# A change to a kernel

A Trainium2 kernel in Tile for eight cores. Each change is traced through the code before it is run; then its result is given, and at the end why.

## The inputs

From the reference program:

~~~python
kernel_name = 'mk_vit_tower_cls_d1_tok_img512_r4_650008'
~~~

The reference program's inputs, by name, type and shape, before any split over the cores:

~~~text
x: bfloat16 [64, 3, 224, 224]
cls_tok: bfloat16 [1, 1, 128]
L0_tok_W_main: bfloat16 [64, 768]
L0_tok_b_main: bfloat16 [64]
L0_tok_W_sx: bfloat16 [16, 768]
L0_tok_b_sx: bfloat16 [16]
L0_tok_W_sy: bfloat16 [16, 768]
L0_tok_b_sy: bfloat16 [16]
L0_tok_ln_g: bfloat16 [128]
L0_tok_ln_b: bfloat16 [128]
L0_attn_w_qkv: bfloat16 [384, 128]
L0_attn_w_proj: bfloat16 [128, 128]
L0_attn_b_proj: bfloat16 [128]
L0_ffn_router_w: bfloat16 [64, 128]
L0_ffn_bias: bfloat16 [64]
L0_ffn_shared_w_gate: bfloat16 [2, 64, 128]
L0_ffn_shared_w_up: bfloat16 [2, 64, 128]
L0_ffn_shared_w_down: bfloat16 [2, 128, 64]
L0_ffn_w_gate: bfloat16 [64, 64, 128]
L0_ffn_w_up: bfloat16 [64, 64, 128]
L0_ffn_w_down: bfloat16 [64, 128, 64]
~~~

## The kernel

This version passes the check below.

~~~python
import numpy as np
import ml_dtypes
import concourse.bass as bass
from concourse import mybir
BF = mybir.dt.bfloat16
F16 = mybir.dt.float16
F32 = mybir.dt.float32
AF = mybir.ActivationFunctionType
ALU = mybir.AluOpType
AX = mybir.AxisListType
PSUM = bass.MemoryType.PSUM
T = 394
S = 197
CAP = 2364.0
ZBIG = 1e18
TANH = (3,)
START = (0.0, 8.0, 16.0, 24.0)
WLOW = (8.0, 24.0)
SLOTS = (12, 26, 40, 54)
EVAC_ACT = ((0, 0), (1, 0), (2, 0), (3, 0))
SQ1_ACT = (0, 1)
SQ2_ACT = (0, 1)
SQ3_ACT = (0, 1, 2, 3)
GB_ACT = (0, 1, 2)
LAG = 5
OUT_LAG = 5
STEP = {(0, 16): 1.0, (1, 16): 1.0, (2, 16): 1.0, (3, 16): 1.0, (2, 29): -1, (3, 23): 0.5, (2, 1): -0.5, (0, 2): -1, (1, 2): -1, (2, 2): -1, (3, 2): -1}
KIND = {(1, 3): 'L', (1, 4): 'H', (1, 5): 'L', (0, 15): 'H', (0, 16): 'H', (0, 17): 'L', (0, 18): 'H', (0, 19): 'H', (0, 20): 'L', (0, 21): 'H', (0, 22): 'H', (0, 23): 'L', (0, 24): 'H', (0, 25): 'H', (0, 26): 'L', (0, 27): 'H', (0, 28): 'H', (0, 29): 'L', (0, 30): 'H', (0, 31): 'H', (0, 1): 'H', (0, 2): 'H', (0, 3): 'H', (0, 4): 'H', (0, 5): 'H', (0, 6): 'H', (0, 7): 'H'}
WARM = (4096, 1280, 2560)
GROUP = [list(range(8))]
TS = (0, 98, 197, 295)
RS = (0, 98, 197, 295)
def input_shard_spec():
    return {}
def _consts():
    I = np.eye(128, dtype=np.float32)
    C = I - 1.0 / 128
    M = [C.copy()] + [np.zeros((128, 128), np.float32) for _ in range(4)]
    for o in range(16):
        M[1][80 + o] = C[64 + o]
        M[2][64 + o] = C[80 + o]
        M[3][112 + o] = C[96 + o]
        M[4][96 + o] = C[112 + o]
    sel = np.zeros((128, 128), np.float32)
    for r in range(128):
        sel[r // 2, r] = 1.0
    cn = np.zeros((128, 2), np.float32)
    cn[0:98, 0] = 1.0
    cn[0:99, 1] = 1.0
    R = np.zeros((128, 128), np.float32)
    R[:80, :80] = I[:80, :80]
    R[64:80, 80:96] = np.eye(16)
    R[96:112, 96:112] = np.eye(16)
    R[96:112, 112:128] = np.eye(16)
    M.append(R @ C)
    h = np.concatenate(M + [I, sel, cn], 1).astype(np.float16)
    ones = np.full((128, 128), 1.0 / 128, np.float32)
    b = np.concatenate([I, ones, np.ones((128, 32), np.float32)], 1).astype(ml_dtypes.bfloat16)
    f = np.zeros((128, 4), np.float32)
    f[:, 0] = 1e-5
    f[16::32, 1] = 1.0
    w = np.zeros((8, 8), np.float16)
    for p in range(8):
        w[p, :p] = 1.0
    return h, b, f, w
def kernel(tc, ins, outs):
    nc = tc.nc
    out = outs[0]
    with (
        tc.tile_pool(name="dp", bufs=1, space=bass.MemoryType.DRAM) as dp,
        tc.tile_pool(name="cst", bufs=1) as cst,
        tc.tile_pool(name="img", bufs=2) as img,
        tc.tile_pool(name="wk", bufs=4) as wk,
        tc.tile_pool(name="st", bufs=4) as st,
        tc.tile_pool(name="moe", bufs=3) as mo,
        tc.tile_pool(name="a2p", bufs=8) as a2p,
        tc.tile_pool(name="xp", bufs=3) as xp,
        tc.tile_pool(name="pep", bufs=3) as pep,
        tc.tile_pool(name="pgu", bufs=2, space=PSUM) as pgu,
        tc.tile_pool(name="pfr", bufs=4, space=PSUM) as pfr,
    ):
        _body(tc, nc, ins, out, dp, cst, img, wk, st, mo, a2p, xp, pep, pgu, pfr)
def _body(tc, nc, ins, out, dp, cst, img, wk, st, mo, a2p, xp, pep, pgu, pfr):
    V, A, P, G = nc.vector, nc.scalar, nc.tensor, nc.gpsimd
    pid = nc.sync.partition_id()
    def D(name):
        return ins[name][:]
    ch, cb, cf, cw = _consts()
    h_sb = cst.tile([128, 1026], F16, name="h_sb")
    b_sb = cst.tile([128, 288], BF, name="b_sb")
    f_sb = cst.tile([128, 4], F32, name="f_sb")
    wp_sb = cst.tile([8, 2], F16, name="wp_sb")
    wn = cst.tile([128, 2048], BF, name="wn")
    V.memset(wn[64:128, 0:768], 0.0)
    V.memset(wn[:, 768:1024], 0.0)
    V.memset(wn[:, 1792:2048], 0.0)
    xt = {}
    def load_x(q):
        t = xp.tile([128, 14, 224], BF, name=f"xt{q}", tag="xt")
        for i in range(2):
            for c in range(3):
                src = ins["x"][bass.ds(pid * 2 + (16 * q + i), 1), c, :, :]
                nc.sync.dma_start(
                    out=t[64 * i + 16 * c : 64 * i + 16 * c + 16],
                    in_=src.rearrange("o (ph py) x -> py (o ph) x", py=16),
                )
        xt[q] = t
    f2 = "o c y x -> o (c y x)"
    nc.sync.dma_start(out=wn[64:80, 0:768], in_=D("L0_tok_W_sx"))
    sy = D("L0_tok_W_sy").rearrange("o (c y) -> o c y", c=3)
    wn3 = wn[:, 0:768].rearrange("o (c y) -> o c y", c=3)
    nc.sync.dma_start(out=wn3[96:112, :, 128:256], in_=sy[:, :, 0:128])
    A.dma_start(out=wn[0:64, 0:768], in_=D("L0_tok_W_main").rearrange(f2) if len(ins["L0_tok_W_main"].shape) == 4 else D("L0_tok_W_main"))
    A.dma_start(out=wn3[112:128, :, 0:128], in_=sy[:, :, 128:256])
    A.dma_start(out=b_sb[:], in_=nc.inline_tensor(cb, name="cb")[:])
    load_x(0)
    G.dma_start(out=f_sb[:], in_=nc.inline_tensor(cf, name="cf")[:])
    A.preload_act_table_set("natural_log_exp_and_others")
    cwd = nc.inline_tensor(cw, name="cw")
    V.memset(wp_sb[:, 1:2], 1.0)
    M = [h_sb[:, 128 * k : 128 * k + 128] for k in range(6)]
    id16, sel = h_sb[:, 768:896], h_sb[0:64, 896:1024]
    idb, onesD, ones32 = b_sb[:, 0:128], b_sb[:, 128:256], b_sb[:, 256:288]
    epsc, onec = f_sb[:, 0:1], f_sb[:, 1:2]
    vec = cst.tile([128, 8], BF, name="vec")
    vecf = cst.tile([128, 8], F32, name="vecf")
    def col(ap):
        return ap.unsqueeze(1)
    V.memset(vec[:], 0.0)
    G.dma_start(out=vec[0:64, 0:1], in_=col(D("L0_tok_b_main")))
    G.dma_start(out=vec[64:80, 0:1], in_=col(D("L0_tok_b_sx")))
    G.dma_start(out=vec[96:112, 0:1], in_=col(D("L0_tok_b_sy")))
    G.dma_start(out=vec[:, 1:2], in_=col(D("L0_tok_ln_g")))
    G.dma_start(out=vec[:, 2:3], in_=col(D("L0_tok_ln_b")))
    G.dma_start(out=vec[:, 3:4], in_=col(D("L0_attn_b_proj")))
    G.dma_start(out=vec[:, 4:5], in_=D("cls_tok").rearrange("a b d -> d (a b)"))
    G.tensor_copy(out=vecf[:], in_=vec[:])
    G.dma_start(out=h_sb[:], in_=nc.inline_tensor(ch, name="ch")[:])
    qkv_n = cst.tile([128, 3, 128], BF, name="qkv_n")
    G.dma_start(out=qkv_n[:], in_=D("L0_attn_w_qkv").rearrange("(t o) d -> o t d", t=3))
    pr_n = cst.tile([128, 128], BF, name="pr_n")
    G.dma_start(out=pr_n[:], in_=D("L0_attn_w_proj"))
    rw_n = cst.tile([64, 128], BF, name="rw_n")
    G.dma_start(out=rw_n[:], in_=D("L0_ffn_router_w"))
    rb = cst.tile([100, 64], BF, name="rb")
    G.dma_start(out=rb[:], in_=D("L0_ffn_bias").partition_broadcast(100))
    load_x(1)
    load_x(2)
    load_x(3)
    wn3g = cst.tile([128, 2, 4, 128], BF, name="wn3g")
    wn3d = cst.tile([128, 64, 8], BF, name="wn3d")
    for t, n in enumerate(("gate", "up")):
        src = D("L0_ffn_w_" + n).rearrange("e (c h k) d -> c e h k d", c=8, h=2)[bass.ds(pid, 1)]
        for h_ in range(2):
            nc.sync.dma_start(out=wn3g[h_::2, t].rearrange("e k d -> e (k d)"), in_=src[:, :, h_].rearrange("o e k d -> (o e) (k d)"))
    nc.sync.dma_start(out=wn3d[:], in_=D("L0_ffn_w_down").rearrange("e d (c f) -> c d e f", c=8)[bass.ds(pid, 1)].rearrange("o d e f -> (o d) e f"))
    sh_n = cst.tile([128, 3, 128], BF, name="sh_n")
    for t, n in enumerate(("gate", "up")):
        nc.sync.dma_start(out=sh_n[:, t], in_=D("L0_ffn_shared_w_" + n).rearrange("e f d -> (e f) d"))
    nc.sync.dma_start(out=sh_n[:, 2].rearrange("d (e f) -> d e f", e=2), in_=D("L0_ffn_shared_w_down").rearrange("e d f -> d e f"))
    nc.sync.dma_start(out=wp_sb[:, 0:1], in_=cwd[bass.ds(pid, 1), :].rearrange("o r -> r o"))
    bc = cst.tile([128, 1], F32, name="bc")
    vec16 = cst.tile([128, 1], F16, name="vec16")
    G.tensor_copy(out=vec16[:], in_=vec[:, 0:1])
    def bank(dt=F32):
        return pfr.tile([128, 512 if dt == F32 else 1024], dt, name="pb", tag="pb")
    def bank2():
        return pgu.tile([128, 2, 512], F32, name="p2", tag="p2")
    wz = cst.tile([128, 256], BF, name="wz")
    V.memset(wz[:], 0.0)
    def warm(pb, cols):
        while cols > 0:
            n = min(cols, 256)
            P.matmul(pb[:, 0:n], wz[:, 0:128], wz[:, 0:n], start=True, stop=True)
            cols -= n
    wt = cst.tile([128, 16, 128], BF, name="wt")
    V.memset(wt[:], 0.0)
    warm(bank(), WARM[0])
    wtp = [bank(BF), bank(BF)]
    V.tensor_copy(out=wn[:, 1024:1792], in_=wn[:, 0:768])
    wnv = wn[:].rearrange("o (y x) -> o y x", x=16)
    for px in range(16):
        P.transpose(wtp[px // 8][:, 128 * (px % 8) : 128 * (px % 8) + 128], wnv[:, :, px], idb)
    for k in range(2):
        v = wtp[k][:].rearrange("p (x o) -> p x o", o=128)
        V.tensor_copy(out=wt[:, 8 * k : 8 * k + 8, 0:64], in_=v[:, :, 0:64])
        A.copy(out=wt[:, 8 * k : 8 * k + 8, 96:128], in_=v[:, :, 96:128])
        if k == 0:
            A.copy(out=wt[:, 8:16, 64:80], in_=v[:, :, 64:80])
        else:
            A.copy(out=wt[:, 0:8, 80:96], in_=v[:, :, 64:80])
    pb = bank()
    warm(pb, WARM[1])
    P.matmul(pb[:, 0:1], M[5], vec16[:], start=True, stop=True)
    V.tensor_copy(out=bc[:], in_=pb[:, 0:1])
    wq = cst.tile([128, 128], BF, name="wq")
    wkz = cst.tile([128, 2, 4, 2, 16], BF, name="wkz")
    wv = cst.tile([128, 128], BF, name="wv")
    wpr = cst.tile([128, 128], BF, name="wpr")
    rwT = cst.tile([128, 64], BF, name="rwT")
    rbf = cst.tile([100, 64], F32, name="rbf")
    G.memset(wkz[:], 0.0)
    def attn_weights():
        pb = bank(BF)
        for t in range(3):
            P.transpose(pb[:, 128 * t : 128 * t + 128], qkv_n[:, t, :], idb)
        P.transpose(pb[:, 384:512], pr_n[:], idb)
        P.transpose(pb[:, 512:576], rw_n[:], idb[0:64, 0:64])
        V.tensor_copy(out=wq[:], in_=pb[:, 0:128])
        kv4 = pb[:, 128:256].rearrange("o (j r d) -> o j r d", j=4, r=2)
        for r in range(2):
            V.tensor_copy(out=wkz[:, r, :, r], in_=kv4[:, :, r])
        A.copy(out=wv[:], in_=pb[:, 256:384])
        A.copy(out=wpr[:], in_=pb[:, 384:512])
        V.tensor_copy(out=rwT[:], in_=pb[:, 512:576])
        G.tensor_copy(out=rbf[:], in_=rb[:])
    wmy = cst.tile([128, 12, 128], BF, name="wmy")
    wall = cst.tile([128, 8, 12, 128], BF, name="wall")
    wsh = cst.tile([128, 3, 128], BF, name="wsh")
    def moe_weights():
        pa, pb = bank(BF), bank(BF)
        for t in range(2):
            for k in range(4):
                P.transpose(pa[:, 128 * (4 * t + k) : 128 * (4 * t + k) + 128], wn3g[:, t, k, :], idb)
        wdf = wn3d[:].rearrange("d e f -> d (e f)")
        for k in range(4):
            P.transpose(pb[:, 128 * k : 128 * k + 128], wdf[:, k::4], idb)
        for k in range(3):
            P.transpose(pb[:, 512 + 128 * k : 640 + 128 * k], sh_n[:, k, :], idb)
        V.tensor_copy(out=wmy[:, 0:8].rearrange("p b c -> p (b c)"), in_=pa[:])
        A.copy(out=wmy[:, 8:12].rearrange("p b c -> p (b c)"), in_=pb[:, 0:512])
        V.tensor_copy(out=wsh[:, 0:2].rearrange("p b c -> p (b c)"), in_=pb[:, 512:768])
        V.tensor_scalar(out=wsh[:, 2], in0=pb[:, 768:896], scalar1=0.5, scalar2=None, op0=ALU.mult)
        wf = wall[:].rearrange("p r b c -> p r (b c)")
        with tc.collective(replica_groups=GROUP, shared_outs=[wf], sems=1) as cc:
            (recv,) = cc.sems
            inc = cc.remote_dma_broadcast_einops(wf, wmy[:].rearrange("p b c -> p (b c)"), remote_sem=recv, repeat="R p f -> S p R f")
            cc.wait_inc(recv, inc, acquire=[wf])
    KP = 456
    qk = [cst.tile([128, 3, KP], F16, name=f"qk_{i}") for i in range(4)]
    v17 = [cst.tile([128, 4, 8, 17], F16, name=f"v17_{i}") for i in range(4)]
    hns = [cst.tile([128, KP], F16, name=f"hn_{i}") for i in range(4)]
    for i in range(4):
        G.memset(qk[i][:, :, T:KP], 0.0)
        G.memset(hns[i][:, T:KP], 0.0)
        G.memset(v17[i][:, :, :, 16:17], 1.0)
    ztot = cst.tile([128, 4, 2, 2, 16], F32, name="ztot")
    zer = cst.tile([64, T], F16, name="zer")
    G.memset(zer[:], 0.0)
    onesr = h_sb[0:100, 1024:1026]
    allc = [cst.tile([8, 64], F16, name=f"allc{q}") for q in range(4)]
    KT = ((0, 128), (128, 69))
    def rstd_of(sq, n):
        pv = bank()
        P.matmul(pv[:, 0:n], onesD, sq, start=True, stop=True)
        ln = img.tile([128, T], F32, name="ln", tag="ln")
        A.activation(out=ln[:, 0:n], in_=pv[:, 0:n], func=AF.Ln, bias=epsc)
        rs = wk.tile([128, T], F16, name="rs", tag="rs")
        A.activation(out=rs[:, 0:n], in_=ln[:, 0:n], func=AF.Exp, scale=-0.5)
        return rs
    def center(src, dt, act=False):
        pc = bank()
        P.matmul(pc[:, 0:T], M[0], src, start=True, stop=True)
        hc = (wk if dt == F16 else img).tile([128, T], dt, name="hc", tag="hc" if dt == F16 else "hc32")
        V.tensor_copy(out=hc[:], in_=pc[:, 0:T])
        sq = wk.tile([128, T], BF, name="sq", tag="sq")
        if act:
            A.activation(out=sq[:], in_=pc[:, 0:T], func=AF.Square)
        else:
            V.tensor_tensor(out=sq[:], in0=hc[:], in1=hc[:], op=ALU.mult)
        return hc, sq
    onec2 = b_sb[:, 256:257]
    qkd = dp.tile([128, 3, T + 2], F16, name="qkd")
    vd = dp.tile([2, 8, S, 16], F16, name="vd")
    tmq = cst.tile([128, 16], F16, name="tmq")
    tms = cst.tile([128, S], F32, name="tms")
    tmw = cst.tile([128, 100], F32, name="tmw")
    tmz = cst.tile([128, 2], F32, name="tmz")
    tmo = cst.tile([128, 16], F32, name="tmo")
    ebase = cst.tile([128, 2], F32, name="ebase")
    G.memset(ebase[:, 0:1], float(np.exp(0.25)))
    G.memset(ebase[:, 1:2], -1.0)
    def pool_max(o, a, b):
        G.tensor_tensor(out=o, in0=a, in1=b, op=ALU.subtract)
        G.tensor_scalar(out=o, in0=o, scalar1=0.0, scalar2=None, op0=ALU.max)
        G.tensor_tensor(out=o, in0=o, in1=b, op=ALU.add)
    def pool_add(o, a, b):
        G.tensor_tensor(out=o, in0=a, in1=b, op=ALU.add)
    def fold(src, n, f):
        f(tmw[0:n, 0:98], src[0:n, 0:98], src[0:n, 98:196])
        f(tmw[0:n, 0:1], tmw[0:n, 0:1], src[0:n, 196:197])
        for w, e in ((49, 98), (25, 49), (13, 25), (7, 13), (4, 7), (2, 4), (1, 2)):
            f(tmw[0:n, 0 : e - w], tmw[0:n, 0 : e - w], tmw[0:n, w:e])
    def true_max(q, pes, ot, flag):
        fv = nc.values_load(flag[0:1, 0:1], engines=[mybir.EngineType.Pool], min_val=0, max_val=128)
        with tc.If(fv > 0, preferred_fallthrough_block=False):
            G.dma_start(out=qkd[:], in_=qk[q][:, :, 0 : T + 2])
            for i in range(2):
                for kt, (k0, n) in enumerate(KT):
                    G.dma_start(out=vd[i, :, k0 : k0 + n].rearrange("h s d -> s h d"), in_=v17[q][0:n, 2 * i + kt, :, 0:16])
            prod = pes[0][:].rearrange("p a h s -> p (a h s)")[:, 0:3152].bitcast(F32)
            kv = pes[1][:].rearrange("p a h s -> p (a h s)")[:, 0:3152].bitcast(F16)
            for i in range(2):
                for qt in range(2):
                    n = 128
                    c0 = S * i + 70 * qt
                    for h_ in range(8):
                        G.dma_start(out=tmq[0:n], in_=qkd[16 * h_ : 16 * h_ + 16, 0, c0 : c0 + n].rearrange("c s -> s c"))
                        G.dma_start(out=kv.rearrange("p (d s) -> p d s", s=S), in_=qkd[16 * h_ : 16 * h_ + 16, 1 + h_ % 2, S * i : S * i + S].partition_broadcast(128))
                        kd = kv.rearrange("p (d s) -> p d s", s=S)
                        for u in range(2):
                            pr = prod.rearrange("p (d s) -> p d s", s=S)
                            G.tensor_tensor(out=pr[0:n], in0=tmq[0:n, 8 * u : 8 * u + 8].unsqueeze(2).to_broadcast([n, 8, S]), in1=kd[0:n, 8 * u : 8 * u + 8], op=ALU.mult)
                            for w in (4, 2, 1):
                                G.tensor_tensor(out=pr[0:n, 0:w], in0=pr[0:n, 0:w], in1=pr[0:n, w : 2 * w], op=ALU.add)
                            if u == 0:
                                G.tensor_copy(out=tms[0:n], in_=pr[0:n, 0])
                            else:
                                G.tensor_tensor(out=tms[0:n], in0=tms[0:n], in1=pr[0:n, 0], op=ALU.add)
                        fold(tms, n, pool_max)
                        G.tensor_tensor(out=tms[0:n], in0=tms[0:n], in1=tmw[0:n, 0:1].to_broadcast([n, S]), op=ALU.subtract)
                        G.tensor_tensor(out=tms[0:n], in0=ebase[0:n, 0:1].to_broadcast([n, S]), in1=tms[0:n], op=ALU.pow)
                        fold(tms, n, pool_add)
                        G.tensor_tensor(out=tmz[0:n, 0:1], in0=tmw[0:n, 0:1], in1=ebase[0:n, 1:2], op=ALU.pow)
                        G.dma_start(out=kv.rearrange("p (s d) -> p s d", d=16), in_=vd[i, h_].partition_broadcast(128))
                        vs = kv.rearrange("p (s d) -> p s d", d=16)
                        m = 98
                        pr = prod[:, 0 : 16 * m].rearrange("p (s d) -> p s d", d=16)
                        for u, s0 in enumerate((0, 98)):
                            G.tensor_tensor(out=pr[0:n], in0=tms[0:n, s0 : s0 + m].unsqueeze(2).to_broadcast([n, m, 16]), in1=vs[0:n, s0 : s0 + m], op=ALU.mult)
                            for w, e in ((49, 98), (25, 49), (13, 25), (7, 13), (4, 7), (2, 4), (1, 2)):
                                G.tensor_tensor(out=pr[0:n, 0 : e - w], in0=pr[0:n, 0 : e - w], in1=pr[0:n, w:e], op=ALU.add)
                            if u == 0:
                                G.tensor_copy(out=tmo[0:n], in_=pr[0:n, 0])
                            else:
                                G.tensor_tensor(out=tmo[0:n], in0=tmo[0:n], in1=pr[0:n, 0], op=ALU.add)
                        G.tensor_tensor(out=pr[0:n, 0], in0=tms[0:n, S - 1 : S].to_broadcast([n, 16]), in1=vs[0:n, S - 1], op=ALU.mult)
                        G.tensor_tensor(out=tmo[0:n], in0=tmo[0:n], in1=pr[0:n, 0], op=ALU.add)
                        G.tensor_tensor(out=ot[0:n, i, qt, h_], in0=tmo[0:n], in1=tmz[0:n, 0:1].to_broadcast([n, 16]), op=ALU.mult)
    res = {}
    scored = [0]
    def front(q):
        x = xt[q]
        pf = [bank(), bank()]
        for px in range(16):
            if px in (4, 8, 12):
                yield 0.9
            for i in range(2):
                P.matmul(
                    pf[i][:, 0:196].rearrange("p (a b) -> p a b", a=14),
                    wt[64 * i : 64 * i + 48, px, :],
                    x[64 * i : 64 * i + 48, :, px::16],
                    start=px == 0,
                    stop=px == 15,
                    tile_position=(64 * i, 0),
                )
        fs = wk.tile([128, 2, 14, 14], F16, name="fs", tag="fs")
        for i in range(2):
            V.tensor_copy(out=fs[:, i].rearrange("p a b -> p (a b)"), in_=pf[i][:, 0:196])
        yield 0.9
        pt = bank()
        ptv = pt[:, 0:392].rearrange("p (i a b) -> p i a b", i=2, a=14)
        for i in range(2):
            P.matmul(ptv[:, i], M[0], fs[:, i], start=True, stop=False)
            P.matmul(ptv[:, i, :, 0:13], M[1], fs[:, i, :, 1:14], start=False, stop=False)
            P.matmul(ptv[:, i, :, 1:14], M[2], fs[:, i, :, 0:13], start=False, stop=False)
            P.matmul(ptv[:, i, 0:13, :], M[3], fs[:, i, 1:14, :], start=False, stop=False)
            P.matmul(ptv[:, i, 1:14, :], M[4], fs[:, i, 0:13, :], start=False, stop=True)
            if i == 0:
                yield 0.9
        t0 = wk.tile([128, 392], F16, name="t0", tag="t0")
        V.tensor_scalar(out=t0[:], in0=pt[:, 0:392], scalar1=bc[:], scalar2=None, op0=ALU.add)
        sq = wk.tile([128, T], BF, name="sq", tag="sq")
        if q in SQ1_ACT:
            A.activation(out=sq[:, 0:392], in_=pt[:, 0:392], func=AF.Square, bias=bc[:])
        else:
            V.tensor_tensor(out=sq[:, 0:392], in0=t0[:], in1=t0[:], op=ALU.mult)
        yield 3.1
        rs = rstd_of(sq[:, 0:392], 392)
        t1 = wk.tile([128, 2, 196], F16, name="t1", tag="t1")
        V.tensor_tensor(out=t1[:].rearrange("p i n -> p (i n)"), in0=t0[:], in1=rs[:, 0:392], op=ALU.mult)
        h = wk.tile([128, 2, S], F16, name="h", tag="h")
        V.tensor_scalar(out=h[:, :, 1:S], in0=t1[:], scalar1=vecf[:, 1:2], scalar2=vecf[:, 2:3], op0=ALU.mult, op1=ALU.add)
        A.copy(out=h[:, :, 0], in_=vecf[:, 4:5].to_broadcast([128, 2]))
        hf = h[:].rearrange("p i n -> p (i n)")
        yield 2.3
        hn = hns[q]
        hc, sq = center(hf, F16, q in SQ2_ACT)
        yield 2.3
        rs = rstd_of(sq[:], T)
        V.tensor_tensor(out=hn[:, 0:T], in0=hc[:], in1=rs[:], op=ALU.mult)
        yield 2.2
        for t, w in enumerate((wq[:], wkz[:, 0], wkz[:, 1])):
            pa = bank()
            P.matmul(pa[:, 0:T], w if t == 0 else w.rearrange("p j a d -> p (j a d)"), hn[:, 0:T], start=True, stop=True)
            if (q, t) in EVAC_ACT:
                A.copy(out=qk[q][:, t, 0:T], in_=pa[:, 0:T])
            else:
                V.tensor_copy(out=qk[q][:, t, 0:T], in_=pa[:, 0:T])
        pb = bank()
        for c in range(4):
            o = S * (c // 2) + 128 * (c % 2)
            P.matmul(pb[:, 128 * c : 128 * c + 128], hn[:, o : o + 128], wv[:], start=True, stop=True)
        V.tensor_copy(out=v17[q][:, :, :, 0:16], in_=pb[:].rearrange("p (c h d) -> p c h d", c=4, d=16))
        yield 2.8
        ot = wk.tile([128, 2, 2, 8, 16], F16, name="ot", tag="ot")
        pes = [None, None]
        def scores(i, kt):
            k0, n = KT[kt]
            if kt == 0:
                pes[i] = pep.tile([128, 2, 8, 198], BF, name="pe", tag="pe")
            pe = pes[i]
            for jj in range(2):
                ps = bank2()
                for r in range(2):
                    for b in range(2):
                        j = 2 * jj + b
                        rw = slice(32 * j, 32 * j + 32)
                        P.matmul(ps[:, b, 198 * r : 198 * r + 198], qk[q][rw, 1 + r, S * i + k0 : S * i + k0 + 128], qk[q][rw, 0, S * i : S * i + 198], start=True, stop=True, tile_position=(32 * j, 0))
                A.activation(out=pe[0:n, kt, 4 * jj : 4 * jj + 4].rearrange("p (b r) s -> p b (r s)", b=2), in_=ps[0:n, :, 0:396], func=AF.Exp, scale=0.25)
        def outer(i):
            pe = pes[i]
            po = bank()
            for h_ in range(8):
                for qt in range(2):
                    o0 = 136 * qt + 17 * h_
                    for kt, (k0, n) in enumerate(KT):
                        P.matmul(po[:, o0 : o0 + 17], pe[0:n, kt, h_, 70 * qt : 70 * qt + 128], v17[q][0:n, 2 * i + kt, h_, :], start=kt == 0, stop=kt == 1)
            pov = po[:, 0:272].rearrange("p (c d) -> p c d", d=17)
            rz = ztot[:, q, 1, i]
            V.tensor_copy(out=ztot[:, q, 0, i], in_=pov[:, :, 16])
            V.reciprocal(out=rz, in_=ztot[:, q, 0, i])
            V.tensor_tensor(out=ot[:, i].rearrange("p t h d -> p (t h) d"), in0=pov[:, :, 0:16], in1=rz.unsqueeze(2).to_broadcast([128, 16, 16]), op=ALU.mult)
        scores(0, 0)
        yield 1.5
        scores(0, 1)
        yield 1.5
        scores(1, 0)
        yield 0.8
        outer(0)
        yield 0.8
        scores(1, 1)
        scored[0] += 2
        yield 2.0
        outer(1)
        big = wk.tile([128, 64], BF, name="big", tag="big")
        V.tensor_scalar(out=big[:], in0=ztot[:, q].rearrange("p a i c -> p (a i c)"), scalar1=ZBIG, scalar2=None, op0=ALU.is_gt)
        yield 0.8
        pz = bank()
        P.matmul(pz[0:1, 0:64], onec2, big[:], start=True, stop=True)
        flag = wk.tile([1, 1], mybir.dt.int32, name="flag", tag="flag")
        V.tensor_reduce(out=flag[:], in_=pz[0:1, 0:64], axis=AX.X, op=ALU.max)
        true_max(q, pes, ot, flag)
        yield 1.2
        pq = bank(F16)
        for i in range(2):
            for qt in (1, 0):
                c = 198 * i + 70 * qt
                P.transpose(pq[:, c : c + 128], ot[:, i, qt].rearrange("p h d -> p (h d)"), id16)
        o16 = wk.tile([128, 2, S], F16, name="o16", tag="o16")
        A.copy(out=o16[:], in_=pq[:, 0:396].rearrange("p (i s) -> p i s", i=2)[:, :, 0:S])
        yield 1.2
        pp = bank()
        P.matmul(pp[:, 0:T], wpr[:], o16[:].rearrange("p i s -> p (i s)"), start=True, stop=True)
        h2 = st.tile([128, T], F16, name="h2", tag="h2")
        V.scalar_tensor_tensor(out=h2[:], in0=pp[:, 0:T], scalar=vecf[:, 3:4], in1=hf, op0=ALU.add, op1=ALU.add)
        yield 1.0
        y = st.tile([128, T + 2], F16, name="y", tag="y")
        V.memset(y[:, T : T + 2], 0.0)
        hc, sq = center(h2[:], F32, q in SQ3_ACT)
        yield (2.3, "V3")
        rs = rstd_of(sq[:], T)
        V.tensor_tensor(out=y[:, 0:T], in0=hc[:], in1=rs[:], op=ALU.mult)
        res[f"y{q}"] = y
        res[f"h{q}"] = h2
        gB = st.tile([128, T], BF, name="gB", tag="gB")
        res[f"g{q}"] = gB
        yield 2.3
        pr = bank()
        for t in range(4):
            P.matmul(pr[0:100, 64 * t : 64 * t + 64], y[:, RS[t] : RS[t] + 100], rwT[:], start=True, stop=True)
        lg = wk.tile([100, 4, 64], F32, name="lg", tag="lg")
        V.tensor_tensor(out=lg[:], in0=pr[0:100, 0:256].rearrange("p (t e) -> p t e", t=4), in1=rbf[:].unsqueeze(1).to_broadcast([100, 4, 64]), op=ALU.add)
        m8 = wk.tile([100, 4, 8], F32, name="m8", tag="m8")
        for t in range(4):
            V.max(out=m8[:, t], in_=lg[:, t])
        gm = wk.tile([100, 2, 4, 64], F16, name="gm", tag="gm")
        em = wk.tile([100, 4, 64], F32, name="em", tag="em")
        V.tensor_tensor(out=gm[:, 1], in0=lg[:], in1=m8[:, :, 5:6].to_broadcast([100, 4, 64]), op=ALU.is_ge)
        yield 1.5 if q == 0 else 4.0
        pc = bank()
        for t in range(4):
            P.matmul(pc[0:1, 0:64], onesr[:, t % 2 : t % 2 + 1], gm[:, 1, t], start=t == 0, stop=t == 3)
        cnt = wk.tile([1, 64], F16, name="cnt", tag="cnt")
        V.tensor_copy(out=cnt[:], in_=pc[0:1, 0:64])
        with tc.collective(replica_groups=GROUP, shared_outs=[allc[q][:]], sems=1) as cc:
            (recv,) = cc.sems
            inc = cc.remote_dma_broadcast_einops(allc[q][:], cnt[:], remote_sem=recv, repeat="R p f -> S (R p) f")
            cc.wait_inc(recv, inc, acquire=[allc[q][:]])
        yield 2.0 if q in TANH else (2.0, "X")
        V.tensor_tensor(out=em[:], in0=lg[:], in1=m8[:, :, 0:1].to_broadcast([100, 4, 64]), op=ALU.subtract)
        if q in TANH:
            A.activation(out=em[:], in_=em[:], func=AF.Tanh, scale=0.5)
            V.tensor_scalar(out=lg[:], in0=em[:], scalar1=-1.0, scalar2=1.0, op0=ALU.mult, op1=ALU.add)
            V.reciprocal(out=lg[:], in_=lg[:])
            V.scalar_tensor_tensor(out=em[:], in0=em[:], scalar=1.0, in1=lg[:], op0=ALU.add, op1=ALU.mult)
        else:
            A.activation(out=em[:], in_=em[:], func=AF.Exp)
        den = wk.tile([100, 3, 4], F32, name="den", tag="den")
        V.tensor_reduce(out=den[:, 0], in_=em[:], axis=AX.X, op=ALU.add)
        V.tensor_tensor(out=em[:], in0=em[:], in1=gm[:, 1], op=ALU.mult)
        V.tensor_reduce(out=den[:, 1], in_=em[:], axis=AX.X, op=ALU.add)
        V.scalar_tensor_tensor(out=den[:, 1], in0=den[:, 0], scalar=1e-9, in1=den[:, 1], op0=ALU.mult, op1=ALU.add)
        V.reciprocal(out=den[:, 2], in_=den[:, 1])
        V.tensor_tensor(out=gm[:, 0], in0=em[:], in1=den[:, 2].unsqueeze(2).to_broadcast([100, 4, 64]), op=ALU.mult)
        yield 3.0 if q == 0 else 5.0
        pg = bank(F16)
        pgv = pg[0:64, 0:800].rearrange("p (s i n) -> p s i n", s=2, i=2)
        for s in (1, 0):
            for t in range(4):
                n = 98 + 2 * (t % 2)
                P.transpose(pgv[:, s, t // 2, 98 * (t % 2) : 98 * (t % 2) + n], gm[0:n, s, t, :], id16[0:n, 0:n])
        rk = img.tile([64, T], F32, name="rk", tag="rk")
        V.tensor_tensor_scan(out=rk[:, 0:S], data0=pgv[:, 1, 0, 0:S], data1=zer[:, 0:S], initial=0.0, op0=ALU.add, op1=ALU.add)
        V.tensor_tensor_scan(out=rk[:, S:T], data0=pgv[:, 1, 1, 0:S], data1=zer[:, 0:S], initial=rk[:, S - 1 : S], op0=ALU.add, op1=ALU.add)
        yield 2.0 if q == 0 else 4.0
        po = bank()
        for p in range(q + 1):
            P.matmul(po[0:64, 0:1], allc[p][:], wp_sb[:, 0:1] if p == q else wp_sb[:, 1:2], start=p == 0, stop=p == q)
        lim = wk.tile([64, 1], F32, name="lim", tag="lim")
        V.tensor_scalar(out=lim[:], in0=po[0:64, 0:1], scalar1=-1.0, scalar2=CAP, op0=ALU.mult, op1=ALU.add)
        gk = wk.tile([64, T], F16, name="gk", tag="gk")
        V.scalar_tensor_tensor(out=gk[:].rearrange("p (i n) -> p i n", i=2), in0=rk[:].rearrange("p (i n) -> p i n", i=2), scalar=lim[:], in1=pgv[:, 0, :, 0:S], op0=ALU.is_le, op1=ALU.mult)
        yield 1.0 if q == 0 else 4.0
        pgb = bank()
        P.matmul(pgb[:, 0:T], sel, gk[:], start=True, stop=True)
        (A.copy if q in GB_ACT else V.tensor_copy)(out=gB[:], in_=pgb[:, 0:T])
    obuf = cst.tile([99, 4, 4, 128], BF, name="obuf")
    ogat = [cst.tile([128, 8, 512], BF, name=f"ogat{i}") for i in range(2)]
    accs = {}
    def moe_up(q, k):
        if q == 0 and k == 3:
            accs[0] = bank()
            warm(accs[0], WARM[2])
        y, gB = res[f"y{q}"], res[f"g{q}"]
        ws = [wsh[:, t] for t in range(3)] if k == 0 else [wall[:, (k - 1) // 4, 4 * t + (k - 1) % 4] for t in range(3)]
        if k % 3 < 2:
            p2 = bank2()
            pG, pU = p2[:, 0], p2[:, 1]
        else:
            pG, pU = bank(), bank()
        P.matmul(pG[:, 0:T], ws[0], y[:, 0:T], start=True, stop=True)
        P.matmul(pU[:, 0:T], ws[1], y[:, 0:T], start=True, stop=True)
        s = mo.tile([128, T], BF, name="s", tag="s")
        A.activation(out=s[:], in_=pG[:, 0:T], func=AF.Silu)
        kind = KIND.get((q, k), "HL"[(k + 1) % 2])
        if kind in "HC":
            u = mo.tile([128, T], BF, name="u", tag="u")
            A.copy(out=u[:], in_=pU[:, 0:T])
            uin = u[:]
        else:
            uin = pU[:, 0:T]
        a1 = (a2p if k == 0 else mo).tile([128, T], BF, name="a1", tag="a2" if k == 0 else "a1")
        V.tensor_tensor(out=a1[:], in0=s[:], in1=uin, op=ALU.mult)
        a2 = a1
        if k > 0:
            a2 = a2p.tile([128, T], BF, name="a2", tag="a2")
            e = V if kind in "HD" or (q == 3 and k > 27) else G
            e.tensor_tensor(out=a2[:], in0=a1[:], in1=gB[:], op=ALU.mult)
        return ws[2], a2
    def moe_down(q, k, wd, a2):
        if k == 0 and q > 0:
            accs[q] = bank()
        P.matmul(accs[q][:, 0:T], wd, a2[:], start=k == 0, stop=k == 32)
    def moe_sum(q):
        h2 = res[f"h{q}"]
        acc = accs[q]
        oT = mo.tile([128, T + 2], BF, name="oT", tag="oT")
        G.memset(oT[:, T : T + 2], 0.0)
        V.tensor_tensor(out=oT[:, 0:T], in0=acc[:, 0:T], in1=h2[:], op=ALU.add)
        res[f"o{q}"] = oT
    def moe_out(q):
        oT = res[f"o{q}"]
        halves = ((0, 4),) if q < 3 else ((0, 2), (2, 4))
        of = out[:, :, :].rearrange("b s d -> (b s) d")[q * 3152 : (q + 1) * 3152].rearrange("(r s) d -> s r d", r=8)
        og = ogat[q % 2][0:99].rearrange("p r f -> p (r f)")
        ogs = [og[:, 1024 * t0 : 1024 * t1].rearrange("p (r f) -> p r f", r=8) for t0, t1 in halves]
        obs = []
        for t0, t1 in halves:
            po = bank(BF)
            for t in range(t0, t1):
                P.transpose(po[0:99, 128 * t : 128 * t + 128], oT[:, t : t + 393 : 4], idb)
            ob = obuf[:, q, t0:t1].rearrange("p t d -> p (t d)")
            if t0 == 0:
                A.copy(out=ob, in_=po[0:99, 128 * t0 : 128 * t1])
            else:
                V.tensor_copy(out=ob, in_=po[0:99, 128 * t0 : 128 * t1])
            obs.append(ob)
        with tc.collective(replica_groups=GROUP, shared_outs=ogs, sems=len(ogs)) as cc:
            incs = [
                cc.remote_dma_broadcast_einops(g, ob, remote_sem=sm, repeat="R p f -> S p R f")
                for g, ob, sm in zip(ogs, obs, cc.sems)
            ]
            for g, sm, inc in zip(ogs, cc.sems, incs):
                cc.wait_inc(sm, inc, acquire=[g])
        for (t0, t1), g in zip(halves, ogs):
            o4 = of[0:392].rearrange("(p t) r d -> p r t d", t=4)[:, :, t0:t1]
            nc.sync.dma_start(out=o4.rearrange("p r t d -> p r (t d)"), in_=g[0:98])
            if t0 == 0:
                nc.sync.dma_start(out=of[392:394].rearrange("t r d -> r t d").rearrange("r t d -> r (t d)").unsqueeze(0), in_=g[98:99, :, 0:256])
    step = [0]
    def moe_all():
        pend, outs_due = [], []
        for q in range(4):
            for k in range(33):
                pend.append((q, k) + moe_up(q, k))
                if len(pend) > LAG:
                    e = pend.pop(0)
                    moe_down(*e)
                    if e[1] == 32:
                        moe_sum(e[0])
                        outs_due.append((step[0] + OUT_LAG, e[0]))
                if outs_due and outs_due[0][0] <= step[0]:
                    moe_out(outs_due.pop(0)[1])
                step[0] += 1
                yield 0.62
        for e in pend:
            moe_down(*e)
        moe_sum(3)
        moe_out(3)
    fr = [front(q) for q in range(4)]
    nxt = [None] * 4
    vt = list(START)
    count = [0] * 4
    manual = {mybir.EngineType.PE, mybir.EngineType.Activation}
    with tc.manual_schedule(engines=manual):
        live = set(range(4))
        parked = {}
        pend_ln = {}
        loaded = prepared = started = False
        switched = [None]
        moe_gen, mvt = moe_all(), None
        moe_live = True
        while live or parked or moe_live:
            if not loaded and (min(vt[i] for i in live) if live else 99) >= WLOW[0]:
                attn_weights()
                loaded = True
            if not prepared and (min(vt[i] for i in live) if live else 99) >= WLOW[1]:
                moe_weights()
                prepared = True
            if not started and scored[0] == 8 and 0 not in live:
                started, mvt = True, min(vt[i] for i in live) if live else 0.0
            for q in list(parked):
                if step[0] >= parked[q]:
                    if switched[0] != parked[q]:
                        switched[0] = parked[q]
                        A.preload_act_table_set("natural_log_exp_and_others")
                    del parked[q]
                    live.add(q)
                    vt[q] = mvt - 0.01 * (4 - q)
            cand = [(vt[i], i) for i in live]
            early = [c for c in cand if pend_ln.get(c[1])]
            if started and moe_live:
                cand.append((mvt, 4))
            if not cand:
                break
            v, q = min(early if started and early and step[0] == 0 else cand)
            if q == 4:
                d = next(moe_gen, None)
                if d is None:
                    moe_live = False
                else:
                    mvt += d
                continue
            pend_ln[q] = False
            count[q] += 1
            d = next(fr[q], None)
            if d is None:
                live.discard(q)
                continue
            if isinstance(d, tuple):
                d, nm = d
                pend_ln[q] = True
                if started:
                    live.discard(q)
                    parked[q] = next(x for x in SLOTS if x > step[0] + 3)
            vt[q] += d + STEP.get((q, count[q]), 0.0)
~~~

## The check

Each version is built for the chip and then run in the instruction-level simulator with its race detector on. The run must end, and the outputs must be finite and agree with the reference within bounds. A version can fail by a data race, a semaphore race, a deadlock, NaN or inf, wrong values, a read of memory that it has not written, or a refusal by the build. The simulator fills memory that was never written with NaN and refuses most reads of bytes that still belong to an earlier tile. Tile gives a tile its slot at its first write; tiles of one tag take their slots in the order in which the code first writes them, while other ready work may be reordered; a deadlock over slots is found when the kernel is built. The race detector takes semaphore waits and drains, with what follows from them, as order. Queue order serves between TensorE's matmuls and transposes, except in the row-tile case below; on another engine it does not order a compute instruction's write after an earlier compute instruction's read, whatever the distance. It also counts as data races, when nothing orders them, two engines on one PSUM bank and 32-partition quadrant, reads included; two matmuls from different row tiles of one tiling mode into one bank and quadrant; and two Pool instructions in which different Q7 cores both read or both write the same 16 partitions, the cores being counted from each operand's start partition. A wait on an engine's compute instruction covers its earlier compute instructions. Most reads of SBUF or PSUM bytes last written under another tensor's name are refused, padding included.

## Change 1, to the kernel above

~~~diff
--- before.py
+++ after.py
@@ -502,8 +502,8 @@
         if q in TANH:
             A.activation(out=em[:], in_=em[:], func=AF.Tanh, scale=0.5)
             V.tensor_scalar(out=lg[:], in0=em[:], scalar1=-1.0, scalar2=1.0, op0=ALU.mult, op1=ALU.add)
-            V.reciprocal(out=lg[:], in_=lg[:])
-            V.scalar_tensor_tensor(out=em[:], in0=em[:], scalar=1.0, in1=lg[:], op0=ALU.add, op1=ALU.mult)
+            G.tensor_scalar(out=em[:], in0=em[:], scalar1=1.0, scalar2=None, op0=ALU.add)
+            G.tensor_tensor(out=em[:], in0=em[:], in1=lg[:], op=ALU.divide)
         else:
             A.activation(out=em[:], in_=em[:], func=AF.Exp)
         den = wk.tile([100, 3, 4], F32, name="den", tag="den")
~~~

### Trace

1. One hunk, inside `front(q)` under `if q in TANH:`, so only q = 3 (`TANH = (3,)`). Two Vector instructions go: `V.reciprocal(out=lg[:], in_=lg[:])` and the `V.scalar_tensor_tensor` writing `em`. Two Pool instructions come: `G.tensor_scalar` adding 1.0 to `em` in place, and `G.tensor_tensor` with `op=ALU.divide`, out `em`, inputs `em` and `lg`. Buffers: `em` and `lg`, both `[100, 4, 64]` F32 in SBUF, pool `wk`. No PSUM bank, semaphore, tag or shape changes.

2. Arithmetic. With d = logit − max ≤ 0 and t = tanh(d/2), the old code forms (t + 1) · 1/(1 − t) = exp(d). The kept `V.tensor_scalar(out=lg[:], in0=em[:], scalar1=-1.0, scalar2=1.0, op0=ALU.mult, op1=ALU.add)` gives lg = 1 − t. The new first line gives em = t + 1, the second em = (t + 1)/(1 − t). Sample: d = 0 gives t = 0 and 1/1 = 1; d = −2 gives t ≈ −0.7616, 0.2384/1.7616 ≈ 0.1353 = exp(−2). The operand order is numerator in0, denominator in1, if divide is in0/in1, as `subtract` in `pool_max` is in0 − in1. The value agrees.

3. Can the denominator be zero? t lies in (−1, 0], so 1 − t lies in [1, 2]. No inf or NaN arises. At t = −1 the numerator is 0, as before.

4. Does `lg` still hold 1 − t when Pool reads it? The Vector write of `lg` reads `em` before Pool overwrites `em`. Tile records both: a read of `em` by V followed by a write by G (WAR), and a write of `lg` by V followed by a read by G (RAW). `manual_schedule(engines=manual)` names only PE and Activation, and concerns ordering; the cross-engine waits still come from tile access history. The Tanh activation writes `em` on ScalarE before both.

5. Pool to Pool: the second instruction reads `em` written by the first. The Trainium skill's GPSIMD page warns that consecutive Pool instructions are no barrier between Q7 cores, when a core reads partitions another wrote. Here all operands start at partition 0 and span 100 partitions, so core k handles 16k..16k+15 in both instructions; core 6 handles 96–99. No cross-core access occurs. Tile also tracks the RAW on `em`. The same in-place chain stands in `pool_max`.

6. After: `V.tensor_reduce(out=den[:, 0], in_=em[:], ...)` and `V.tensor_tensor(out=em[:], in0=em[:], in1=gm[:, 1], ...)` read `em` written by Pool; a RAW that Tile gives a semaphore. Release of `lg` now depends on Pool's read; tag `lg` has 4 buffers and four fronts write one each, so no front needs a recycled slot. `em` likewise has four tiles for four slots.

7. Legality: is GpSimd allowed these operands? Both are SBUF, so the PSUM prohibition does not bite. `G.tensor_scalar` with `scalar2=None` and an immediate is used in `pool_max`. `G.tensor_tensor` is used with mult, add, subtract and pow in `true_max`. Is `ALU.divide` accepted on Pool, FP32? The Trainium skill does not say which ALU operations a Pool tensor_tensor takes. The kernel's own use of `pow` on Pool, with FP32 inputs, is inside an `If` but is still built, so Pool's elementwise path accepts an unusual operation. That lends divide credence without proving it.

8. Could it deadlock? Pool's queue carries moe `G.tensor_tensor` multiplies, `G.memset` for `oT`, and the `values_load`/`If` of `true_max`, plus remote traffic. The q = 3 router pair comes after q = 3's own `true_max`. Pool's order is scheduler-chosen among ready work, and its multiplies need `gB` of earlier q values; for q = 3 they need `gB` of q = 3, issued after this point. The pair itself waits on V and ACT work that precedes it in code, and V waits on nothing later than the pair. No cycle forms; slots are untouched. The PE/ACT order is fixed in code order, consistent with dependency order.

9. Precision: a division instead of reciprocal and multiply differs by rounding in FP32; `gm` is F16 afterwards. Selection uses `gm[:, 1]`, computed earlier from `lg` before it is overwritten, so routing is unaffected.

10. Weighed: ordering, slots and values close. The riskiest new access is Pool's read of `lg` and `em` after Vector's write and read, closed by Tile's RAW and WAR tracking of those tiles. The remaining doubt is whether the build accepts `ALU.divide` in a Pool tensor_tensor. The forecast is a pass, with refusal the main alternative.

Verdict before the run: it passes the check (chance of passing: 77 in 100).

### Result

The version was refused by the build.

~~~text
AssertionError: tensor_tensor on nc.gpsimd: divide with in0 dt.float32, in1 dt.float32 and out dt.float32 has no Pool-engine datapath: with a floating-point out the Pool engine runs only pow, or add, subtract and mult on floating-point inputs (neuron-cc: NCC_IBIR766 "the Pool engine only supports pow/add/subtract/mult for float TensorTensor", or NCC_IXCG966 / NCC_IXCG083 when in0 is a 32- or 64-bit integer); use nc.vector.tensor_tensor
~~~

## Trying a fix

The build message refuses a Pool tensor_tensor with divide, in0, in1 and out all float32. That is the added `G.tensor_tensor(out=em[:], in0=em[:], in1=lg[:], op=ALU.divide)`: `em` and `lg` are F32 tiles. With a floating-point output, Pool runs only pow, or add, subtract and mult on floating-point inputs, so the printed pow in `true_max` did not vouch for divide. The line before it only adds 1.0 and is kept. The repair tried here forms (t + 1)/(1 - t) on Pool, where the change puts it. `ebase[:, 1:2]` already holds -1.0 and serves as a pow exponent in `true_max`; the same form inverts `lg`, and a mult finishes the quotient. No other printed line uses divide.

~~~diff
--- before.py
+++ after.py
@@ -504,5 +504,7 @@
             V.tensor_scalar(out=lg[:], in0=em[:], scalar1=-1.0, scalar2=1.0, op0=ALU.mult, op1=ALU.add)
             G.tensor_scalar(out=em[:], in0=em[:], scalar1=1.0, scalar2=None, op0=ALU.add)
-            G.tensor_tensor(out=em[:], in0=em[:], in1=lg[:], op=ALU.divide)
+            lgf = lg[:].rearrange("p t e -> p (t e)")
+            G.tensor_tensor(out=lgf, in0=lgf, in1=ebase[0:100, 1:2].to_broadcast([100, 256]), op=ALU.pow)
+            G.tensor_tensor(out=em[:], in0=em[:], in1=lg[:], op=ALU.mult)
         else:
             A.activation(out=em[:], in_=em[:], func=AF.Exp)
~~~

Pow and mult are both on the message's list, with F32 operands. The base 1 - t lies between 1 and 2, so the power -1 is finite and the product equals the old one up to rounding. Every Pool operand starts at partition 0 and spans 100 partitions, so each core keeps its own. No tile or slot is added. The remaining risk is a fault hidden behind the refusal, such as ordering around the Pool instructions, which looks small. Chance of passing: 91 in 100.

The patched version passed the check.

The run confirms that the build accepts a Pool pow and a Pool mult here and that the values agree; the patched version was not run on a chip. The patch cures the fault for the check. It gives up the single divide: Pool now runs three instructions, and `lg` is overwritten with its inverse. The quotient stays on Pool. Inverting `lg` with the old `V.reciprocal` before a Pool mult would be another place.

## Why change 1 failed

The deciding rule is stated by the build message: a Pool tensor_tensor with a floating-point output has a fixed short list of operations, and the builder asserts as the instruction is made. Before the change the quotient was formed on the Vector engine, by `V.reciprocal` and a multiply, so this Pool limit did not apply to it.

On a chip. The build refuses this version, so no program exists and nothing reaches a chip.

The trace in hindsight. Step 7 asked the deciding question, "Is `ALU.divide` accepted on Pool, FP32?", and then left it open. It took the kernel's `op=ALU.pow` on Pool as credence for divide. Pow is itself one of the four permitted operations, so its presence says nothing about a fifth.

The printed code gave a hint the other way: every Pool `tensor_tensor` in the kernel before the change uses `ALU.mult`, `ALU.add`, `ALU.subtract` or `ALU.pow`, exactly the permitted set. `pool_max` builds a maximum out of subtract, a `tensor_scalar` max and add, and `true_max` takes a reciprocal by raising to the `-1.0` in `ebase`. Detours of that sort suggest a narrow Pool operation set; the list itself is stated by the message. Step 10 did name this refusal as the main alternative, yet the forecast gave 77 for a pass.

Steps 2, 3 and 5 hold: the quotient is the intended value, its denominator lies in [1, 2], and each core keeps to its own partitions. The patched version relies on all three, and its pass agrees with them.

To carry over. When float elementwise work moves to the Pool engine, check each `tensor_tensor` operation against pow, add, subtract and mult; one unusual operation already in use there does not vouch for another.
